# Filler rows for the first-choice row tables in DRAM, and the semaphore count that gates the first expert pass

A Trainium2 kernel in raw Bass, reviewed for correctness before it was run.

## The reference

~~~python
import numpy as np
import jax
import jax.numpy as jnp
def _softmax(x, axis=-1):
    return jax.nn.softmax(x, axis=axis)
def _gelu(x):
    return jax.nn.gelu(x, approximate=True)
def _silu(x):
    return jax.nn.silu(x)
def _sigmoid(x):
    return jax.nn.sigmoid(x)
def _layernorm(x, axis=-1, eps=1e-05):
    m = jnp.mean(x, axis=axis, keepdims=True)
    v = jnp.var(x, axis=axis, keepdims=True)
    return (x - m) / jnp.sqrt(v + eps)
def _scatter_add(tgt, idx, src, axis=0):
    return tgt.at[idx].add(src)
def _segment_sum(src, seg, n):
    return jax.ops.segment_sum(src, seg, n)
kernel_name = 'mk_xattn_ffn_d1_seqx_r4_3fc444'
def setup_inputs(seed: int=0):
    np.random.seed(seed)
    _w = jnp.asarray
    def _rec_inputs():
        import jax
        import jax.numpy as jnp
        _rk = jax.random.key(seed)
        x = -1.394e-06 + 0.9999 * jax.random.normal(jax.random.fold_in(_rk, 1), (128, 128, 256), jnp.float32)
        _lenS = 128 - jax.random.randint(jax.random.fold_in(_rk, 7), (128,), 0, max(1, 128 // 4) + 1, jnp.int32)
        _lenS2 = 128 - jax.random.randint(jax.random.fold_in(_rk, 8), (128,), 0, max(1, 128 // 4) + 1, jnp.int32)
        _ctx_1024P = jax.random.normal(jax.random.fold_in(_rk, 11), (128, 16, 256), jnp.float32)
        _ctx_1024c = jax.random.dirichlet(jax.random.fold_in(_rk, 511), 0.3 * jnp.ones((16,), jnp.float32), (128, 128))
        _ctx_1024t = jnp.einsum('bsk,bkd->bsd', _ctx_1024c, _ctx_1024P)
        _ctx_1024t = _ctx_1024t * jax.lax.rsqrt(jnp.mean(jnp.square(_ctx_1024t)) + 1e-12) * 0.953939
        ctx_1024 = -0.000292821 + 1.00034 * (_ctx_1024t + 0.3 * jax.random.normal(jax.random.fold_in(_rk, 611), (128, 128, 256), jnp.float32))
        return (x, ctx_1024)
    x, ctx_1024 = _rec_inputs()
    def _L0_xattn_setup():
        import jax, jax.numpy as jnp
        import numpy as np
        B, N, T = (2, 512, 512)
        ENC, DEC, HID = (256, 256, 256)
        HEADS = 16
        DH = HID // HEADS
        HALF = DH // 2
        LAMBDA_INIT = 0.8
        key = jax.random.key(seed)
        ks = jax.random.split(key, 9)
        s = 0.02
        return {'encoder_feature': jax.random.normal(ks[0], (B, N, ENC), jnp.float32), 'decoder_feature': jax.random.normal(ks[1], (B, T, DEC), jnp.float32), 'Wq': jax.random.normal(ks[2], (HID, DEC), jnp.float32) * s, 'Wk': jax.random.normal(ks[3], (HID, ENC), jnp.float32) * s, 'Wv': jax.random.normal(ks[4], (HID, ENC), jnp.float32) * s, 'lambda_q1': jax.random.normal(ks[5], (HALF,), jnp.float32) * 0.1, 'lambda_q2': jax.random.normal(ks[6], (HALF,), jnp.float32) * 0.1, 'lambda_k1': jax.random.normal(ks[7], (HALF,), jnp.float32) * 0.1, 'lambda_k2': jax.random.normal(ks[8], (HALF,), jnp.float32) * 0.1}
    _L0_xattn_all = _L0_xattn_setup()
    _L0_xattn_in = {k: v for k, v in _L0_xattn_all.items() if k in ('Wq', 'Wk', 'Wv', 'lambda_q1', 'lambda_q2', 'lambda_k1', 'lambda_k2')}
    del _L0_xattn_all
    def _L0_ffn_setup():
        import jax, jax.numpy as jnp
        import numpy as np
        H = 256
        M = 128
        E = 16
        TOP_K = 2
        SCALE = 2.5
        NORM_TOPK = True
        B, S = (1, 256)
        def _moe(x, gate_w, w_gate, w_up, w_down, ws_gate, ws_up, ws_down):
            T = x.shape[0]
            shared = jax.nn.silu(x @ ws_gate) * (x @ ws_up) @ ws_down
            scores = jax.nn.sigmoid(x.astype(jnp.float32) @ gate_w.T.astype(jnp.float32))
            topk_w, topk_idx = jax.lax.top_k(scores, TOP_K)
            if NORM_TOPK and TOP_K > 1:
                topk_w = topk_w / (topk_w.sum(-1, keepdims=True) + 1e-20)
            topk_w = topk_w * SCALE
            route = jnp.zeros((T, E), topk_w.dtype).at[jnp.arange(T)[:, None], topk_idx].set(topk_w)
            g = jnp.einsum('th,ehm->etm', x, w_gate)
            u = jnp.einsum('th,ehm->etm', x, w_up)
            eo = jnp.einsum('etm,emh->eth', jax.nn.silu(g) * u, w_down)
            routed = jnp.einsum('te,eth->th', route.astype(x.dtype), eo)
            return routed + shared
        key = jax.random.key(seed)
        ks = jax.random.split(key, 8)
        std = 0.02
        return {'hidden_states': jax.random.normal(ks[0], (B, S, H), jnp.float32), 'gate_w': jax.random.normal(ks[1], (E, H), jnp.float32) * std, 'w_gate': jax.random.normal(ks[2], (E, H, M), jnp.float32) * std, 'w_up': jax.random.normal(ks[3], (E, H, M), jnp.float32) * std, 'w_down': jax.random.normal(ks[4], (E, M, H), jnp.float32) * std, 'ws_gate': jax.random.normal(ks[5], (H, M), jnp.float32) * std, 'ws_up': jax.random.normal(ks[6], (H, M), jnp.float32) * std, 'ws_down': jax.random.normal(ks[7], (M, H), jnp.float32) * std}
    _L0_ffn_all = _L0_ffn_setup()
    _L0_ffn_in = {k: v for k, v in _L0_ffn_all.items() if k in ('gate_w', 'w_gate', 'w_up', 'w_down', 'ws_gate', 'ws_up', 'ws_down')}
    del _L0_ffn_all
    return {'x': x, 'ctx_1024': ctx_1024, 'L0_xattn_Wq': _L0_xattn_in['Wq'], 'L0_xattn_Wk': _L0_xattn_in['Wk'], 'L0_xattn_Wv': _L0_xattn_in['Wv'], 'L0_xattn_lambda_q1': _L0_xattn_in['lambda_q1'], 'L0_xattn_lambda_q2': _L0_xattn_in['lambda_q2'], 'L0_xattn_lambda_k1': _L0_xattn_in['lambda_k1'], 'L0_xattn_lambda_k2': _L0_xattn_in['lambda_k2'], 'L0_ffn_gate_w': _L0_ffn_in['gate_w'], 'L0_ffn_w_gate': _L0_ffn_in['w_gate'], 'L0_ffn_w_up': _L0_ffn_in['w_up'], 'L0_ffn_w_down': _L0_ffn_in['w_down'], 'L0_ffn_ws_gate': _L0_ffn_in['ws_gate'], 'L0_ffn_ws_up': _L0_ffn_in['ws_up'], 'L0_ffn_ws_down': _L0_ffn_in['ws_down']}
def reference(x, ctx_1024, L0_xattn_Wq, L0_xattn_Wk, L0_xattn_Wv, L0_xattn_lambda_q1, L0_xattn_lambda_q2, L0_xattn_lambda_k1, L0_xattn_lambda_k2, L0_ffn_gate_w, L0_ffn_w_gate, L0_ffn_w_up, L0_ffn_w_down, L0_ffn_ws_gate, L0_ffn_ws_up, L0_ffn_ws_down):
    import jax
    import jax.numpy as jnp
    def _L0_xattn_ref(encoder_feature, decoder_feature, Wq, Wk, Wv, lambda_q1, lambda_q2, lambda_k1, lambda_k2):
        import jax, jax.numpy as jnp
        import numpy as np
        B, N, T = (2, 512, 512)
        ENC, DEC, HID = (256, 256, 256)
        HEADS = 16
        DH = HID // HEADS
        HALF = DH // 2
        LAMBDA_INIT = 0.8
        b, n, _ = encoder_feature.shape
        _, t, _ = decoder_feature.shape
        hid = Wq.shape[0]
        dh = hid // HEADS
        half = dh // 2
        q = decoder_feature @ Wq.T
        k = encoder_feature @ Wk.T
        v = encoder_feature @ Wv.T
        q = q.reshape(b, t, 2 * HEADS, half).transpose(0, 2, 1, 3)
        k = k.reshape(b, n, 2 * HEADS, half).transpose(0, 2, 1, 3)
        v = v.reshape(b, n, HEADS, dh).transpose(0, 2, 1, 3)
        lam = jnp.exp(jnp.sum(lambda_q1 * lambda_k1)) - jnp.exp(jnp.sum(lambda_q2 * lambda_k2)) + LAMBDA_INIT
        scale = 1.0 / jnp.sqrt(jnp.float32(half))
        att = jax.nn.softmax(jnp.einsum('bhtd,bhnd->bhtn', q, k) * scale, axis=-1)
        att = att.reshape(b, HEADS, 2, t, n)
        att = att[:, :, 0] - lam * att[:, :, 1]
        out = jnp.einsum('bhtn,bhnd->bhtd', att, v)
        return out.transpose(0, 2, 1, 3).reshape(b, t, hid)
    def _L0_ffn_ref(hidden_states, gate_w, w_gate, w_up, w_down, ws_gate, ws_up, ws_down):
        import jax, jax.numpy as jnp
        import numpy as np
        H = 256
        M = 128
        E = 16
        TOP_K = 2
        SCALE = 2.5
        NORM_TOPK = True
        B, S = (1, 256)
        def _moe(x, gate_w, w_gate, w_up, w_down, ws_gate, ws_up, ws_down):
            T = x.shape[0]
            shared = jax.nn.silu(x @ ws_gate) * (x @ ws_up) @ ws_down
            scores = jax.nn.sigmoid(x.astype(jnp.float32) @ gate_w.T.astype(jnp.float32))
            topk_w, topk_idx = jax.lax.top_k(scores, TOP_K)
            if NORM_TOPK and TOP_K > 1:
                topk_w = topk_w / (topk_w.sum(-1, keepdims=True) + 1e-20)
            topk_w = topk_w * SCALE
            route = jnp.zeros((T, E), topk_w.dtype).at[jnp.arange(T)[:, None], topk_idx].set(topk_w)
            g = jnp.einsum('th,ehm->etm', x, w_gate)
            u = jnp.einsum('th,ehm->etm', x, w_up)
            eo = jnp.einsum('etm,emh->eth', jax.nn.silu(g) * u, w_down)
            routed = jnp.einsum('te,eth->th', route.astype(x.dtype), eo)
            return routed + shared
        b, s, h = hidden_states.shape
        x = hidden_states.reshape(-1, h)
        out = _moe(x, gate_w, w_gate, w_up, w_down, ws_gate, ws_up, ws_down)
        return out.reshape(b, s, h)
    x = x + _L0_xattn_ref(ctx_1024, _layernorm(x, axis=-1), L0_xattn_Wq, L0_xattn_Wk, L0_xattn_Wv, L0_xattn_lambda_q1, L0_xattn_lambda_q2, L0_xattn_lambda_k1, L0_xattn_lambda_k2)
    x = x + _L0_ffn_ref(_layernorm(x, axis=-1), L0_ffn_gate_w, L0_ffn_w_gate, L0_ffn_w_up, L0_ffn_w_down, L0_ffn_ws_gate, L0_ffn_ws_up, L0_ffn_ws_down)
    return x
_drawn_inputs = setup_inputs
def setup_inputs(seed=0):
    import zlib
    import numpy as np
    out = dict(_drawn_inputs(seed))
    spreads = {}
    factors = {'L0_xattn_Wq': 6.906,
     'L0_xattn_Wk': 6.917,
     'L0_xattn_lambda_q1': 8.0,
     'L0_xattn_lambda_q2': 8.0,
     'L0_xattn_lambda_k1': 8.0,
     'L0_xattn_lambda_k2': 6.544,
     'L0_ffn_gate_w': 2.865,
     'L0_ffn_w_gate': 2.703,
     'L0_ffn_w_up': 2.671,
     'L0_ffn_w_down': 2.67,
     'L0_ffn_ws_gate': 4.845,
     'L0_ffn_ws_up': 4.754,
     'L0_ffn_ws_down': 4.774}
    for name, (base, spread) in spreads.items():
        noise = np.random.default_rng([zlib.crc32(name.encode()), seed]).standard_normal(out[name].shape)
        drawn = base * np.exp(spread * noise) if base else spread * noise
        out[name] = jnp.asarray(drawn.astype(out[name].dtype))
    for name, factor in factors.items():
        out[name] = (out[name] * factor).astype(out[name].dtype)
    return out
~~~

## The kernel before

This version produced NaN or inf:

~~~text
NonfiniteError: base_dram has 3840 nan elements, 11.71875%
~~~

Parts that the change does not touch are left out, as marked.

~~~python
from contextlib import ExitStack
import concourse.bass as bass
from concourse import mybir
ALU = mybir.AluOpType
ACT = mybir.ActivationFunctionType
AX = mybir.AxisListType
F32 = mybir.dt.float32
BF16 = mybir.dt.bfloat16
F32R = mybir.dt.float32r
U32 = mybir.dt.uint32
I32 = mybir.dt.int32
P = 128
HEADS = 16
SUB = 2 * HEADS
PARTS = 3
ROWS = 48
KROWS = ROWS + 2
CHUNK = 4
NCH = 2 * SUB // CHUNK
SLOT = 32
LAMBDA_INIT = 0.8
EPS = 1e-5
ROUTE_SCALE = 2.5
TOPK = 2
COMBINE_AT = (8, 12, 15)
TURN_AT = (7, 11, 15)
# ... lines 27 to 39 left out
def program(nc, x, ctxT, lq1, lk1, lq2, lk2, wqT, wkT, wvT, gate_wT, w_gu, w_dn, ws_gu, ws_dn, out):
    NB, _, D = x.shape
    NS = NB // 2
    T = NB * P
    E = gate_wT.shape[-1]
    NT = T // P + E
    E2 = TOPK * E
    REG = T + 2 * P
    N_FIRST = E // 2 * REG
    N_SECOND = (NT + E) * P
    DK = D // P
    SHH = SUB // 2
    DH = D // HEADS
    HALF = DH // 2
    SW = 2 * P
    HID = w_dn.shape[0]
    VW = 2 * HEADS * SLOT
    RW = 2 * D + 8
    C_POS, C_E, C_W, C_TOK = 2 * D, 2 * D + 2, 2 * D + 4, 2 * D + 6
    NOWHERE = 1 << 22
    RING = 16
# ... lines 61 to 63 left out
    stack_dram = nc.dram_tensor("stack_dram", (2, 2, 2 * PARTS, 2, 2, HALF, SHH, P), BF16, kind="Internal").ap()
    max_dram = nc.dram_tensor("max_dram", (2, 2, 2, 2, SHH, P), BF16, kind="Internal").ap()
    base_dram = nc.dram_tensor("base_dram", (N_FIRST, D), F32, kind="Internal").ap()
    rows_dram = nc.dram_tensor("rows_dram", (N_FIRST, RW - D), F32, kind="Internal").ap()
    rows2_dram = nc.dram_tensor("rows2_dram", (N_SECOND, RW), F32, kind="Internal").ap()
    out_rows = out.rearrange("b p d -> (b p) d")
    with ExitStack() as st:
        def sb(name, shape, dt=F32):
            return st.enter_context(nc.sbuf_tensor(name, shape, dt))
        def ps(name):
            return st.enter_context(nc.psum_tensor(name, [P, 512], F32))
        def sem(name):
            return st.enter_context(nc.semaphore(name))
# ... lines 77 to 81 left out
        w_gu_sb = sb("w_gu_sb", [P, E, DK, 2 * HID])
        w_dn_sb = sb("w_dn_sb", [P, E, D])
        ws_gu_sb = sb("ws_gu_sb", [P, DK, 2 * HID])
        ws_dn_sb = sb("ws_dn_sb", [P, D])
        w_in = sb("w_in", [P, 3, DK, D])
        gw_sb = sb("gw_sb", [P, DK, E])
        stacks = sb("stacks", [P, max(4 * SHH * SW // 2, RING * RW)])
        tok = [stacks[:, i * RW:(i + 1) * RW] for i in range(RING)]
        def stack(n):
            return stacks.bitcast(BF16)[:, n * SHH * SW:(n + 1) * SHH * SW].rearrange("p (u j t) -> p u j t", u=2, j=SHH)
        q_st, k_st = [stack(0), stack(1)], [stack(2), stack(3)]
        prob = [sb(f"prob{i}", [P, 512]) for i in range(4)]
        qp = sb("qp", [P, PARTS, 512], BF16)
        kp = sb("kp", [P, PARTS, 512], BF16)
        q_rest = sb("q_rest", [P, 512])
        k_rest = sb("k_rest", [P, 512])
        x_in = sb("x_in", [P, 2, D])
        c_in = [sb(f"c_in{i}", [P, DK, SW]) for i in range(2)]
        x_res = [sb(f"x_res{i}", [P, 2, D]) for i in range(2)]
        xn = sb("xn", [P, 2, D])
        xnT = sb("xnT", [P, DK, SW])
        v_sb = [sb(f"v_sb{i}", [P, VW]) for i in range(2)]
        mx = sb("mx", [P, 2, SUB])
        mxp = sb("mxp", [P, 2, 2 * SUB], BF16)
        mxT = [sb(f"mxT{i}", [2 * SUB, P], BF16) for i in range(2)]
        rl = sb("rl", [P, SHH])
        oT = [sb(f"oT{i}", [P, SHH // 8, 2 * P]) for i in range(2)]
        o_sc = [sb(f"o_sc{i}", [P, SHH, DH]) for i in range(2)]
        att = sb("att", [P, SHH // 2, DH])
        x2 = [sb(f"x2_{i}", [P, 2, D]) for i in range(2)]
        rowt = [sb(f"rowt{i}", [P, 2, RW]) for i in range(2)]
        h2T = sb("h2T", [P, DK, SW])
        sh_t = sb("sh_t", [P, SW])
        sh_g = sb("sh_g", [P, SW])
        sh_h = sb("sh_h", [P, SW])
        lam_in = sb("lam_in", [P, 4, HALF])
        lam_p = sb("lam_p", [P, 2, HALF])
        lam_s = sb("lam_s", [P, 2])
        lam_e = sb("lam_e", [P, 2])
        ident = sb("ident", [P, P])
        ident_lam = sb("ident_lam", [P, P])
        identb = sb("identb", [P, P], BF16)
        upper = sb("upper", [P, P], BF16)
        onesb = sb("onesb", [P, P], BF16)
        iota_e = sb("iota_e", [P, E])
        neghalf = sb("neghalf", [P, 2])
        bs1 = sb("bs1", [P, 2, 6])
        mv1 = sb("mv1", [P, 2, 2])
        ve1 = sb("ve1", [P, 2])
        bs2 = sb("bs2", [P, 2, 6])
        mv2 = sb("mv2", [P, 2, 2])
        ve2 = sb("ve2", [P, 2])
        ez = sb("ez", [P, 2 * E])
        ez1 = sb("ez1", [P, 2 * E])
        score = sb("score", [P, 2, E])
        top = sb("top", [P, 2, 8])
        topi = sb("topi", [P, 2, 8], U32)
        hot = sb("hot", [P, 2, TOPK, E], BF16)
        hots = sb("hots", [P, 2, E2], BF16)
        den = sb("den", [P, 2])
        den1 = sb("den1", [P, 2])
        rden = sb("rden", [P, 2])
        number = sb("number", [P, 2])
        no_row = sb("no_row", [P, RW])
        base = sb("base", [P, 2, E2])
        pb = sb("pb", [P, 2, E2])
        hotp = sb("hotp", [P, 2, TOPK, E])
        posi = [sb(f"posi{i}", [P, 2], U32) for i in range(2)]
        first_pos = sb("first_pos", [P, E2])
        sign = sb("sign", [P, E2])
        sign_b = sb("sign_b", [P, E2], BF16)
        count = sb("count", [P, E2])
        upto = sb("upto", [E2, E2])
        tiles_i = sb("tiles_i", [P, E2], I32)
        tiles_s = sb("tiles_s", [P, E2], I32)
        tiles_f = sb("tiles_f", [P, E2])
        turn_r = sb("turn_r", [P, E2])
        far_r = sb("far_r", [P, E2])
        stood = sb("stood", [E2, 3])
        tiles_n, turns, far = stood[:, 0:1], stood[:, 1:2], stood[:, 2:3]
        sums = [sb(f"sums{i}", [P, E]) for i in range(4)]
        delta = sb("delta", [P, E])
        near = [sb(f"near{i}", [P, E]) for i in range(2)]
        near_s = [sb(f"near_s{i}", [P, 1]) for i in range(2)]
        last_t = sb("last_t", [E2, 1])
        twice = sb("twice", [E2, 1])
        of_k = sb("of_k", [E2, TOPK])
        jump = sb("jump", [E2, 1])
        iota_t = sb("iota_t", [E2, NT])
        tile_row = sb("tile_row", [1, NT])
        past = sb("past", [E2, NT])
        expert_tab = sb("expert_tab", [1, TOPK * NT], I32)
        row_f = sb("row_f", [1, TOPK * NT])
        row_g = sb("row_g", [1, TOPK * NT])
        over = sb("over", [1, TOPK * NT])
        row_d = sb("row_d", [1, TOPK * NT])
        row_tab = sb("row_tab", [1, TOPK * NT], I32)
        pad_e = sb("pad_e", [1, E])
        pad_f = sb("pad_f", [1, E2])
        pad_tab = sb("pad_tab", [1, E2], I32)
        rows_T = [sb(f"rows_T{i}", [P, DK * P]) for i in range(4)]
        gate = [sb(f"gate{i}", [P, HID]) for i in range(4)]
        hid = [sb(f"hid{i}", [P, HID]) for i in range(4)]
        hid_T = [sb(f"hid_T{i}", [P, P]) for i in range(4)]
        d_w, d_x, d_c, d_ws, d_we = sem("d_w"), sem("d_x"), sem("d_c"), sem("d_ws"), sem("d_we")
        d_res = [sem(f"d_res{i}") for i in range(2)]
        d_qw, d_kw = sem("d_qw"), sem("d_kw")
        d_stk = [sem(f"d_stk{i}") for i in range(2)]
        d_m = [sem(f"d_m{i}") for i in range(2)]
        d_mw = [sem(f"d_mw{i}") for i in range(2)]
        d_scat = [sem(f"d_scat{i}") for i in range(2)]
        d_pad = sem("d_pad")
        d_row = [[sem(f"d_row{ph}_{i}") for i in range(RING)] for ph in range(TOPK)]
        d_eo = [[sem(f"d_eo{ph}_{i}") for i in range(4)] for ph in range(TOPK)]
        v_tab, p_tab, v_row, v_pad, v_near = sem("v_tab"), sem("p_tab"), sem("v_row"), sem("v_pad"), sem("v_near")
        p_tp, a_tp = [sem("p_tp2"), sem("p_tp3")], [sem("a_tp2"), sem("a_tp3")]
        p_gu, a_gate = [sem("p_gu2"), sem("p_gu3")], [sem("a_gate2"), sem("a_gate3")]
        v_hid, p_hp = [sem("v_hid2"), sem("v_hid3")], [sem("p_hp2"), sem("p_hp3")]
        a_hT, p_eo = [sem("a_hT2"), sem("a_hT3")], [sem("p_eo2"), sem("p_eo3")]
        v_res = [sem("v_res2"), sem("v_res3")]
        g_ones, g_num, g_tok = sem("g_ones"), sem("g_num"), sem("g_tok")
        p_xT, p_v, p_q, p_k = sem("p_xT"), sem("p_v"), sem("p_q"), sem("p_k")
        p_hT, p_lg, p_pf, p_mT = sem("p_hT"), sem("p_lg"), sem("p_pf"), sem("p_mT")
        p_st, p_pv, p_mx, p_o, a_o = sem("p_st"), sem("p_pv"), sem("p_mx"), sem("p_o"), sem("a_o")
        p_su, p_sd = sem("p_su"), sem("p_sd")
        a_x, a_v, a_q, a_k, a_sh = sem("a_x"), sem("a_v"), sem("a_q"), sem("a_k"), sem("a_sh")
        a_h, a_e, a_mT, a_exp, a_lam = sem("a_h"), sem("a_e"), sem("a_mT"), sem("a_exp"), sem("a_lam")
        v_q, v_k, v_red, v_mx, v_s1, v_s2 = (sem("v_q"), sem("v_k"), sem("v_red"), sem("v_mx"), sem("v_s1"),
                                             sem("v_s2"))
        v_mxa, v_ps, v_zero, v_sg, v_sh, v_base = (sem("v_mxa"), sem("v_ps"), sem("v_zero"), sem("v_sg"),
                                                   sem("v_sh"), sem("v_base"))
        v_rl, v_cb, v_b1, v_b2, v_lam = sem("v_rl"), sem("v_cb"), sem("v_b1"), sem("v_b2"), sem("v_lam")
        v_one, v_rt, v_hot, v_pf, v_pos, v_w = sem("v_one"), sem("v_rt"), sem("v_hot"), sem("v_pf"), sem("v_pos"), sem("v_w")
        g_set, g_xn, g_qb, g_qs, g_kb, g_ks = (sem("g_set"), sem("g_xn"), sem("g_qb"), sem("g_qs"),
                                               sem("g_kb"), sem("g_ks"))
        g_att, g_x2, g_h2, g_r1, g_r2 = sem("g_att"), sem("g_x2"), sem("g_h2"), sem("g_r1"), sem("g_r2")
        passed = sem("passed")
        SETUP = 32
        N_W = 8
        Q_RUNS, K_RUNS = ((0, 0, 3), (3, 0, 2), (5, 0, 1)), ((0, 0, 2), (2, 0, 2), (4, 0, 1), (5, 2, 1))
        PW_Q, PW_K = len(Q_RUNS) * 16, len(K_RUNS) * 16
        STK = 4 * 16
        MR = 2 * 16
        SCAT = 4 * 16
        ROW = (2 * 16, 16)
        TAB_COUNT, TAB_TILES, TAB_PAST = 2, 6, 21
        RT = 11
        first, lo, hi, end = -4, 4, NS - 4, NS + 2
        def wait(eng, sem, inc, s, j=0, last=None, plain=False):
            if s.k is None:
                v = inc * s.off + j
                if last is not None:
                    v = min(v, inc * last)
                if v > 0:
                    eng.wait_ge(sem, v)
            else:
                eng.wait_ge(sem, s.k * (s.unroll * inc) + (inc * s.off + j))
                if plain or eng.engine in (mybir.EngineType.SP, mybir.EngineType.Pool):
                    eng.sem_inc(passed, 1)
        def wait_par(eng, sems, inc, s):
            ring = len(sems)
            v = inc * (s.off // ring + 1)
            if s.k is None:
                if v > 0:
                    eng.wait_ge(sems[s.off % ring], v)
            else:
                eng.wait_ge(sems[s.off % ring], s.k * (inc * s.unroll // ring) + v)
                if eng.engine in (mybir.EngineType.SP, mybir.EngineType.Pool):
                    eng.sem_inc(passed, 1)
        def pipeline(eng, body, first, lo, hi, end, unroll):
            for it in range(first, lo):
                body(Step(None, it))
            with eng.Fori(0, (hi - lo) // unroll) as k:
                for off in range(unroll):
                    body(Step(k, lo + off, unroll))
            for it in range(hi, end):
                body(Step(None, it))
        def steps(eng, body):
            pipeline(eng, body, first, lo, hi, end, 2)
        NT_HI = 16 + (NT - 23) // 16 * 16
        def tiles(eng, body):
            pipeline(eng, body, -8, 16, NT_HI, NT + 2, 16)
        def load(eng, entry, most):
            return nc.values_load(entry, engines=(eng.engine,), min_val=0, max_val=most,
                                  skip_runtime_bounds_check_because="VectorE clamps the tables' entries")
        def pad_rows(eng, i):
            eng.wait_ge(v_pad, 1)
            for e in range(E if i else 0):
                r = load(eng, pad_tab[0:1, e:e + 1], N_FIRST - P)
                eng.dma_start(rows_dram[bass.ds(r, P), :], no_row[:, D:RW]).then_inc(d_pad, 16)
            for e in range(E, E if i else E2):
                r = load(eng, pad_tab[0:1, e:e + 1], N_SECOND - P)
                eng.dma_start(rows2_dram[bass.ds(r, P), :], no_row[:, :]).then_inc(d_pad, 16)
        block = st.enter_context(nc.Block())
        @block.sync
        def _(sp):
            sp.dma_start(x_in[:, :, :], x_g[0]).then_inc(d_x, 16)
            sp.dma_start(c_in[0][:, :, :], ctxT[0]).then_inc(d_c, 16)
            for n, src in enumerate((wqT, wkT, wvT)):
                sp.dma_start(w_in[:, n, :, :], src).then_inc(d_w, 16)
            sp.dma_start(gw_sb[:, :, :], gate_wT).then_inc(d_w, 16)
            for n, src in enumerate((lq1, lq2, lk1, lk2)):
                sp.dma_start(lam_in[:, n, :], src.partition_broadcast(P)).then_inc(d_w, 16)
            def put_parts(s, n, part, landed):
                for u in range(2):
                    wait(sp, d_stk[u], STK, s, -STK)
                for r, first, m in (Q_RUNS, K_RUNS)[n]:
                    sp.dma_start(stack_dram[s.par(), n, r:r + m].rearrange("r h u d j t -> (d j) (r h u) t"),
                                 part[:, first:first + m, :].rearrange("p r (v t) -> p (r v) t", t=P)).then_inc(landed, 16)
            def load_stacks(s, u):
                p = s.par()
                for n, buf in ((0, q_st[p]), (1, k_st[p])):
                    for h in range(2):
                        sp.dma_start(buf[64 * h:64 * h + ROWS, u, :, :].rearrange("p j t -> p (j t)"), stack_dram[p, n, :, h, u].rearrange("r d j t -> r d (j t)")).then_inc(d_stk[u], 16)
            def max_out(s, u):
                wait(sp, a_mT, 2, s, u + 1)
                wait(sp, d_m[u], MR, s, -MR)
                sp.dma_start(max_dram[s.par(), u].rearrange("r h j t -> (r h j) t"), mxT[u][:, :]).then_inc(d_mw[u], 16)
            def max_in(s, u):
                p = s.par()
                wait(sp, d_mw[u], 16, s, 16)
                for h in range(2):
                    row = 64 * h + ROWS
                    sp.dma_start(q_st[p][row:row + 2, u, :, :], max_dram[p, u, :, h]).then_inc(d_m[u], 16)
            def step(it):
                a, b, n2, d, xs = it.plus(3), it.plus(1), it.plus(2), it.plus(-1), it.plus(4)
                p = it.par()
                if it.k is None and it.off == -3:
                    sp.dma_start(ws_gu_sb[:, :, :], ws_gu).then_inc(d_ws, 16)
                    sp.dma_start(ws_dn_sb[:, :], ws_dn).then_inc(d_ws, 16)
                if b.is_in(0, NS):
                    wait(sp, p_st, NCH, it)
                    load_stacks(b, 1)
                if it.is_in(0, NS):
                    max_out(it, 1)
                    max_in(it, 1)
                if a.is_in(1, NS):
                    wait(sp, p_v, 1, b, 1)
                    sp.dma_start(c_in[1 - p][:, :, :],
                                 ctxT[bass.ds(a.idx(), 1)].rearrange("g p k t -> (g p) k t")).then_inc(d_c, 16)
                if xs.is_in(1, NS):
                    wait(sp, g_xn, 2, xs)
                    sp.dma_start(x_in[:, :, :],
                                 x_g[bass.ds(xs.idx(), 1)].rearrange("g p u d -> (g p) u d")).then_inc(d_x, 16)
                if b.is_in(0, NS):
                    wait(sp, g_x2, 4, it, 0)
                    sp.dma_start(x_res[1 - p][:, :, :],
                                 x_g[bass.ds(b.idx(), 1)].rearrange("g p u d -> (g p) u d")).then_inc(d_res[1 - p], 16)
                if n2.is_in(0, NS):
                    wait(sp, p_st, NCH, it, NCH // 2)
                    wait(sp, d_qw, PW_Q, n2, PW_Q)
                    wait(sp, d_kw, PW_K, n2, PW_K)
                    if n2.k is None and n2.off < 2:
                        sp.wait_ge(g_ones, n2.off + 1)
                    load_stacks(n2, 0)
                if b.is_in(0, NS):
                    max_out(b, 0)
                if a.is_in(0, NS):
                    wait(sp, g_qs, 1, a, 1)
                    put_parts(a, 0, qp, d_qw)
                if b.is_in(0, NS):
                    max_in(b, 0)
                if a.is_in(0, NS):
                    wait(sp, g_ks, 1, a, 1)
                    put_parts(a, 1, kp, d_kw)
                if it.k is None and 0 <= it.off < lo:
                    e = slice(it.off * E // lo, (it.off + 1) * E // lo)
                    sp.dma_start(w_gu_sb[:, e], w_gu[:, e]).then_inc(d_we, 16)
                    sp.dma_start(w_dn_sb[:, e, :], w_dn[:, e]).then_inc(d_we, 16)
            steps(sp, step)
            pad_rows(sp, 0)
            sp.wait_ge(d_pad, 16 * E2)
            for i in range(2):
                sp.wait_ge(d_scat[i], SCAT * (NS // 2))
            sp.wait_ge(v_row, 2)
            sp.wait_ge(p_st, NCH * NS)
            sp.wait_ge(p_mx, NCH * NS)
            def tile(ph, j):
                t = j.plus(8)
                if t.is_in(0, NT):
                    wait_par(sp, d_eo[ph], 16, t.plus(-RING))
                    r = load(sp, row_tab[0:1, bass.ds(t.plus(ph * NT).idx(), 1)], (N_FIRST, N_SECOND)[ph] - P)
                    row, landed = tok[t.off % RING], d_row[ph][t.off % RING]
                    if ph == 0:
                        sp.dma_start(row[:, D:RW], rows_dram[bass.ds(r, P), :]).then_inc(landed, 16)
                        sp.dma_start(row[:, 0:D], base_dram[bass.ds(r, P), :]).then_inc(landed, 16)
                    else:
                        sp.dma_start(row[:, :], rows2_dram[bass.ds(r, P), :]).then_inc(landed, 16)
            for ph in range(TOPK):
                tiles(sp, lambda j: tile(ph, j))
                for i in range(4):
                    sp.wait_ge(d_eo[ph][i], 16 * (NT // 4))
        @block.tensor
        def _(pe):
            pe.wait_ge(d_w, 16 * N_W)
            pe.wait_ge(g_set, SETUP)
            pe.wait_ge(v_lam, 5)
            M0, M1 = ms_ps
            OT, TO = o_ps
            def scores(s, k, i):
                u, c = divmod(k, NCH // 2)
                h, p, j = c // 4, s.par(), CHUNK * (c % 4) + i
                return pe.matmul(st_ps[k % 2][:, i * P:(i + 1) * P], k_st[p][64 * h:64 * h + KROWS, u, j, :],
                                 q_st[p][64 * h:64 * h + KROWS, u, j, :], start=True, stop=True)
            def maxima(s, k, i):
                u, c = divmod(k ^ 4, NCH // 2)
                h, p, j = c // 4, s.par(), CHUNK * (c % 4) + i
                return pe.matmul(mx_ps[k % 2][:, i * P:(i + 1) * P], q_st[p][64 * h:64 * h + ROWS, u, j, :],
                                 k_st[p][64 * h:64 * h + ROWS, u, j, :], start=True, stop=True)
            def both(it, b, k, do_c, do_b):
                u = k // (NCH // 2)
                if do_b:
                    if k % (NCH // 2) == 0:
                        wait(pe, d_stk[u], STK, b, STK)
                    wait(pe, v_red, NCH, b, k - 1)
                if do_c and k % (NCH // 2) == 0:
                    wait(pe, d_m[u], MR, it, MR)
                for i in range(CHUNK):
                    if do_b:
                        mm = maxima(b, k, i)
                        if i == CHUNK - 1:
                            mm.then_inc(p_mx, 1)
                    if do_c:
                        mm = scores(it, k, i)
                        if i == CHUNK - 1:
                            mm.then_inc(p_st, 1)
            def attend(s, k):
                for kk in (k, k + 1):
                    u, c = divmod(kk, NCH // 2)
                    if kk == 0:
                        wait(pe, a_v, 1, s, 1)
                    if kk % 4 == 0:
                        wait(pe, a_o, 4, s, kk // 4)
                    gg = kk // 2 % 2
                    for i in range(2):
                        g = 2 * (kk % 2) + i
                        mm = pe.matmul(OT[SLOT * g:SLOT * (g + 1), gg * SW:(gg + 1) * SW],
                                       v_sb[s.par()][:, (u * HEADS + 2 * c + i) * SLOT:(u * HEADS + 2 * c + i + 1) * SLOT],
                                       prob[kk % 4][:, i * SW:(i + 1) * SW], start=True, stop=True)
                    mm.then_inc(p_pv, 1)
            def turn_out(s, h):
                wait(pe, a_o, 4, s, h + 1)
                wait(pe, v_cb, 4, s, h)
                for gg in range(2):
                    for i in range(2):
                        out_ps, src = TO[:, (2 * gg + i) * P:(2 * gg + i + 1) * P], oT[h % 2][:, gg, i * P:(i + 1) * P]
                        if i == 0:
                            mm = pe.transpose(out_ps, src, ident[:, :])
                        else:
                            mm = pe.matmul(out_ps, src, ident_lam[:, :], start=True, stop=True)
                mm.then_inc(p_o, 1)
            def turn_max(s, u, bank):
                wait(pe, v_mx, 2, s, u + 1, plain=True)
                pe.transpose(bank.bitcast(BF16)[0:2 * SUB, 0:P], mxp[:, u, :], identb[:, :]).then_inc(p_mT, 1)
            def turn(src, bank, done):
                for u in range(2):
                    for h in range(DK):
                        mm = pe.transpose(bank[:, h * SW + u * P:h * SW + (u + 1) * P], src[:, u, h * P:(h + 1) * P],
                                          ident[:, :])
                mm.then_inc(done, 1)
            def project(n, src, bank, m):
                for h in range(DK):
                    mm = pe.matmul(bank[:, m * SW:(m + 1) * SW], w_in[:, n, h, m * P:(m + 1) * P], src[:, h, :],
                                   start=(h == 0), stop=(h == DK - 1))
                return mm
            def value(s, u):
                for h in range(DK):
                    mm = pe.matmul(M0[:, u * SW:(u + 1) * SW], c_in[s.par()][:, h, u * P:(u + 1) * P], w_in[:, 2, h, :],
                                   start=(h == 0), stop=(h == DK - 1))
                return mm
            def side(it, k):
                a, b, d, r = it.plus(3), it.plus(1), it.plus(-1), it.plus(-2)
                do_a, do_b, do_c, do_d, do_r = (s.is_in(0, NS) for s in (a, b, it, d, r))
                early = r.k is None and r.off < 0
                if k in (0, 1) and do_r:
                    if k == 0:
                        if r.k is None and r.off == 0:
                            pe.wait_ge(d_ws, 32)
                        wait(pe, a_h, 1, r, 1)
                    for h in range(DK):
                        mm = pe.matmul(M1[:, k * SW:(k + 1) * SW], ws_gu_sb[:, h, k * HID:(k + 1) * HID], h2T[:, h, :],
                                       start=(h == 0), stop=(h == DK - 1))
                    if k == 1:
                        mm.then_inc(p_su, 1)
                if k == 1 and do_c:
                    wait(pe, a_e, 1, r, 1)
                    if early:
                        wait(pe, v_k, 1, a, 0)
                    turn_max(it, 1, M0)
                if k in (2, 4) and do_b:
                    if k == 2:
                        wait(pe, a_mT, 2, it, 2)
                        if early:
                            wait(pe, v_k, 1, a, 0)
                            wait(pe, d_c, 16, b, 16)
                    mm = value(b, (2, 4).index(k))
                    if k == 4:
                        mm.then_inc(p_v, 1)
                if k == 5 and do_a:
                    wait(pe, g_xn, 2, a, 2)
                    wait(pe, v_sh, 1, r, 1)
                    if early:
                        wait(pe, a_mT, 2, it, 1)
                        wait(pe, v_q, 1, a, 0)
                    turn(xn, M1, p_xT)
                if k == 6 and do_r:
                    wait(pe, v_sh, 1, r, 1)
                    wait(pe, a_v, 1, b, 1, last=NS)
                    if not do_b:
                        wait(pe, a_mT, 2, it, 2, last=NS)
                        wait(pe, a_e, 1, r, 1)
                    for u in range(2):
                        mm = pe.matmul(M0[:, u * D:(u + 1) * D], sh_h[:, u * P:(u + 1) * P], ws_dn_sb[:, :], start=True,
                                       stop=True)
                    mm.then_inc(p_sd, 1)
                if k == 8 and do_r:
                    wait(pe, v_base, 1, r, 1)
                    wait(pe, v_hot, 1, r, 1)
                    flat = hots[:, :, :].rearrange("p u e -> p (u e)")
                    pe.matmul(M0[:, 0:2 * E2], upper[:, :], flat, start=True, stop=True)
                    pe.matmul(M0[:, 2 * E2:4 * E2], onesb[:, :], flat, start=True, stop=True).then_inc(p_pf, 1)
                if k in (8, 9) and do_a:
                    if k == 8:
                        wait(pe, a_x, 1, a, 1)
                    mm = project(0, xnT, M1, k - 8)
                    if k == 9:
                        mm.then_inc(p_q, 1)
                if k in (10, 12) and do_a:
                    if k == 10:
                        wait(pe, v_pf, 1, r, 1)
                        if early:
                            wait(pe, v_k, 1, a, 0)
                            wait(pe, a_v, 1, b, 1)
                            wait(pe, a_mT, 2, it, 2)
                        wait(pe, d_c, 16, a, 16)
                    mm = project(1, c_in[a.par()], M0, (10, 12).index(k))
                    if k == 12:
                        mm.then_inc(p_k, 1)
                if k == 11 and do_b:
                    wait(pe, v_q, 1, a, 1, last=NS)
                    if not do_a:
                        wait(pe, v_sh, 1, r, 1)
                    turn_max(b, 0, M1)
                if k == 13 and do_d:
                    wait(pe, g_h2, 2, d, 2)
                    wait(pe, a_mT, 2, b, 1, last=NS)
                    wait(pe, v_q, 1, a, 1, last=NS)
                    if not do_a:
                        wait(pe, v_sh, 1, r, 1)
                    for u in range(2):
                        for h in range(DK):
                            mm = pe.transpose(M1[:, h * SW + u * P:h * SW + (u + 1) * P],
                                              rowt[d.par()][:, u, D + h * P:D + (h + 1) * P], ident[:, :])
                    mm.then_inc(p_hT, 1)
                if k == 15 and do_d:
                    wait(pe, a_h, 1, d, 1)
                    wait(pe, v_k, 1, a, 1, last=NS)
                    wait(pe, v_pf, 1, r, 1)
                    if early:
                        wait(pe, a_v, 1, b, 1)
                        wait(pe, a_mT, 2, it, 2)
                    for u in range(2):
# ... lines 544 to 586 left out
            def expert_of(ph, t):
                if (ph, t.k is None, t.off) not in held:
                    held[ph, t.k is None, t.off] = load(pe, expert_tab[0:1, bass.ds(t.plus(ph * NT).idx(), 1)], E - 1)
                return held[ph, t.k is None, t.off]
            def tile(ph, j):
# ... lines 592 to 604 left out
                if t.is_in(0, NT):
                    wait(pe, a_tp[ph], 1, t, 1)
                    wait(pe, v_hid[ph], 1, t, -1)
                    for h in range(DK):
                        mm = pe.matmul(gu_ps[t.off % 2][:, 0:2 * HID], rows_T[t.off % 4][:, h * P:(h + 1) * P],
                                       w_gu_sb[:, bass.ds(up, 1), h, :].rearrange("p e n -> p (e n)"), start=(h == 0),
                                       stop=(h == DK - 1))
                    mm.then_inc(p_gu[ph], 1)
# ... lines 613 to 618 left out
                if t.is_in(0, NT):
                    wait(pe, a_hT[ph], 1, t, 1)
                    wait(pe, v_res[ph], 1, t, -1)
                    pe.matmul(eo_ps[t.off % 2][:, 0:D], hid_T[t.off % 4][:, :],
                              w_dn_sb[:, bass.ds(down, 1), :].rearrange("p e n -> p (e n)"), start=True,
                              stop=True).then_inc(p_eo[ph], 1)
            for ph in range(TOPK):
# ... lines 626 to 947 left out
        def _(gp):
            g = nc.gpsimd
            n = 0
            for ins in ([g.memset(ident[:, :], 0.0), g.memset(identb[:, :], 0.0), g.memset(upper[:, :], 1.0),
                         g.memset(onesb[:, :], 1.0), g.memset(neghalf[:, :], -0.5), g.memset(no_row[:, :], 0.0),
                         g.memset(upto[:, :], 1.0), g.memset(of_k[:, 0:1], 0.0), g.memset(of_k[:, 1:2], 1.0),
                         g.memset(sign[:, E:E2], 1.0), g.memset(turn_r[:, E:E2], 0.0), g.memset(far_r[:, E:E2], 0.0),
# ... lines 955 to 985 left out
            g.iota(number[:, :], pattern=[[P, 2]], base=0, channel_multiplier=1,
                   allow_small_or_imprecise_dtypes=True).then_inc(g_set, 1)
            g.memset(no_row[:, C_POS:C_POS + 2], float(NOWHERE)).then_inc(g_set, 1)
            g.iota(no_row.bitcast(U32)[:, C_TOK:C_TOK + 1], pattern=[[0, 1]], base=T,
                   channel_multiplier=0).then_inc(g_set, 1)
            assert n + 4 + 13 == SETUP - 1
# ... lines 992 to 1031 left out
            def scatter(s, u, part):
# ... lines 1033 to 1037 left out
                wait(gp, g_tok, 1, s, 1)
                at = bass.IndirectOffsetOnAxis(ap=posi[p][:, u:u + 1], axis=0)
                if part == 0:
                    g.indirect_dma_start(base_dram[:, :], at, rowt[p][:, u, 0:D], None).then_inc(d_scat[p], 16)
                else:
                    g.indirect_dma_start(rows_dram[:, :], at, rowt[p][:, u, D:RW], None).then_inc(d_scat[p], 16)
# ... lines 1044 to 1076 left out
            def tile(ph, j):
                t = j.plus(-2)
                if t.is_in(0, NT):
# ... lines 1080 to 1082 left out
                    if ph == 0:
                        wait(gp, v_near, 3, t, 3)
                        g.indirect_dma_start(rows2_dram[:, :], bass.IndirectOffsetOnAxis(
                            ap=row.bitcast(U32)[:, C_POS:C_POS + 1], axis=0), row[:, :], None,
                            bounds_check=N_SECOND - 1, oob_is_err=False).then_inc(d_eo[ph][t.off % 4], 16)
                    else:
                        g.indirect_dma_start(out_rows, bass.IndirectOffsetOnAxis(
                            ap=row.bitcast(U32)[:, C_TOK:C_TOK + 1], axis=0), row[:, 0:D], None,
                            bounds_check=T - 1, oob_is_err=False).then_inc(d_eo[ph][t.off % 4], 16)
            for ph in range(TOPK):
                tiles(gp, lambda j: tile(ph, j))
def kernel(x, ctx_1024, L0_xattn_Wq, L0_xattn_Wk, L0_xattn_Wv, L0_xattn_lambda_q1, L0_xattn_lambda_q2,
# ... lines 1095 to 1122 left out
    for name, a in laid.items():
        a = np.ascontiguousarray(a)
        arrays["in_" + name] = a
        args[name] = nc.dram_tensor("in_" + name, a.shape, mybir.dt.from_np(a.dtype), kind="ExternalInput").ap()
    out = nc.dram_tensor("out", x.shape, F32, kind="ExternalOutput").ap()
# ... lines 1128 to 1131 left out
~~~

## The change

Each expert's token rows in DRAM are read back in whole tiles of 128, so the rows after an expert's last token must hold defined data. The first-choice table is split into `rows_dram` (normalised input, position, expert, weight, token) and `base_dram` (the running sum to which the expert output is added). The change writes the filler `no_row[:, 0:D]` into `base_dram` at the same offset where `rows_dram` already gets `no_row[:, D:RW]`. It raises the SP engine's `d_pad` wait to cover the extra transfers.

~~~diff
--- before.py
+++ after.py
@@ -268,8 +268,9 @@
             eng.wait_ge(v_pad, 1)
             for e in range(E if i else 0):
                 r = load(eng, pad_tab[0:1, e:e + 1], N_FIRST - P)
                 eng.dma_start(rows_dram[bass.ds(r, P), :], no_row[:, D:RW]).then_inc(d_pad, 16)
+                eng.dma_start(base_dram[bass.ds(r, P), :], no_row[:, 0:D]).then_inc(d_pad, 16)
             for e in range(E, E if i else E2):
                 r = load(eng, pad_tab[0:1, e:e + 1], N_SECOND - P)
                 eng.dma_start(rows2_dram[bass.ds(r, P), :], no_row[:, :]).then_inc(d_pad, 16)
         block = st.enter_context(nc.Block())
@@ -349,9 +350,9 @@
                     sp.dma_start(w_gu_sb[:, e], w_gu[:, e]).then_inc(d_we, 16)
                     sp.dma_start(w_dn_sb[:, e, :], w_dn[:, e]).then_inc(d_we, 16)
             steps(sp, step)
             pad_rows(sp, 0)
-            sp.wait_ge(d_pad, 16 * E2)
+            sp.wait_ge(d_pad, 16 * 3 * E)
             for i in range(2):
                 sp.wait_ge(d_scat[i], SCAT * (NS // 2))
             sp.wait_ge(v_row, 2)
             sp.wait_ge(p_st, NCH * NS)
~~~

## The check

The check is the build for the chip, then a run in the instruction-level simulator with its race detector on. The run must end, and the outputs must be finite and agree with the reference within bounds. The ways it can end:

A. it passes
B. a data race: two accesses to the same memory (SBUF, PSUM or DRAM) that nothing orders, a PSUM bank conflict among them
C. a semaphore race: a wait that different increments can meet, or an increment or clear that is not ordered with a wait and can change what the wait sees
D. deadlock or hang: instructions wait on each other for ever, whether the build finds the cycle, the simulator stops, or the run times out
E. NaN or inf turns up in an output or on the way
F. wrong values: finite, but they differ from the reference by more than the check allows
G. a read of memory that was never written or still holds another tile's data, or an access out of bounds
H. the build refuses the kernel: no space, an operand or instruction that the hardware rules do not allow, or a check of the builder such as low-precision accumulation
I. the chip stops the program with an error

## The review, before the run

**What the earlier error says.** 3840 elements are 11.71875% of 32768, which is one `[128, 256]` read of `base_dram`. 3840 / 256 = 15 rows. A partly filled tile therefore read 15 rows past an expert's tokens. `rows_dram` is read first at the same `r` and did not complain, because its filler existed. The new line gives `base_dram` the same cover.

**Coverage.** The filler is P rows from `pad_tab[e]`. A partial tile lacks at most 127 rows, so one block suffices. `REG = T + 2 * P` for each pair of experts matches two regions growing towards each other. Their counts sum to at most T, leaving P filler rows each, so filler cannot land on tokens. `base_dram` and `rows_dram` both have N_FIRST rows and take the same positions `posi`, so what holds for one holds for the other. The bound `N_FIRST - P` also suits both.

**Semaphore count.** With `i` set, the first loop runs E = 16 times and now issues two DMAs, so 32. With `i == 0`, the second loop covers E..E2-1, so 16. The total is 48 × 16 = 768, and the wait is `16 * 3 * E` = 768. It is the full total, so no subset of increments from the two issuing engines can meet it early. The old wait of 512 would have been loose, and it was changed. The second caller of `pad_rows` is not shown, but the old count of 2E already passed with one such call. A hidden second wait on `d_pad` would be the danger; none appears in the visible code.

**Reader after writer.** SP reads `base_dram` only after the `d_pad` wait and after both `d_scat` waits of `SCAT * (NS // 2)`. Four scatters per step fit SCAT = 64. Filler and token rows have both landed before the first tile load.

**Filler against scatter (least trust).** The `base_dram` filler waits only on `v_pad`, so the last Pool scatters into `base_dram` may still be in flight. The addresses are disjoint by the region argument. Only a detector that treats an indirect write as the whole tensor would object. `rows_dram` appears to have the same pattern, and the earlier run got past that stage without a report. Successive scatters into one table would also clash under such a rule.

**Source data.** `no_row` is memset to 0.0 in full; the later writes touch only C_POS and C_TOK, all at or above 2D = 512. Columns 0:D stay zero. SP already sent `no_row[:, :]` to `rows2_dram` behind the same `v_pad` wait, so reading 0:D needs no new ordering. Shapes are `[128, 256]` F32 on both sides, so there is no cast.

**Effect on values.** A filler row has zero input and zero base, so its expert result is finite. Its position is built on NOWHERE = 1 << 22, far above N_SECOND - 1 = 20479, so `bounds_check` drops it. In the second pass C_TOK = T is above `T - 1` and is dropped too.

**Surplus tiles.** NT = 144, and some tiles have no tokens. The names `over`, `row_g` and `row_d` suggest a select that redirects them, but that code is hidden. Both first-pass tables use the same `r`, so the change adds no asymmetry. A fault there would be older and not yet reached.

**Ring and tail.** `tok` has 16 slots, reused behind `wait_par(sp, d_eo[ph], 16, t.plus(-RING))`. The closing waits are 144 / 4 = 36 increments on each of four semaphores, and all 144 tiles feed them. `NT_HI` = 128, so loop trips reach tile 135, inside the table. The change does not touch these.

**Hang and build.** Sixteen more plain DMAs reuse an already loaded register, as the phase-0 `tile` does. They wait on nothing new.

**Residual risk.** The earlier run stopped early in the first expert pass. The rest of that pass, the second pass and the final comparison are unproven by it.

A 0.75, B 0.07, C 0.02, D 0.02, E 0.04, F 0.06, G 0.02, H 0.01, I 0.01.

Forecast: A.

## The result

The version failed with a semaphore race.

~~~text
SemaphoreRace: Pool (I-14752) increments semaphore 150:d_eo0_0 from 16 to 32 and is not ordered after SP (I-959)'s wait for it >= 16, which can be met by Pool (I-14728) (incremented it to 16) and also by this update: on hardware the wait may pass after either.
~~~

## The repair

A later version passed the same check. Against the failing version:

~~~diff
--- before.py
+++ after.py
@@ -186,19 +186,19 @@
         d_w, d_x, d_c, d_ws, d_we = sem("d_w"), sem("d_x"), sem("d_c"), sem("d_ws"), sem("d_we")
         d_res = [sem(f"d_res{i}") for i in range(2)]
         d_qw, d_kw = sem("d_qw"), sem("d_kw")
         d_stk = [sem(f"d_stk{i}") for i in range(2)]
         d_m = [sem(f"d_m{i}") for i in range(2)]
         d_mw = [sem(f"d_mw{i}") for i in range(2)]
         d_scat = [sem(f"d_scat{i}") for i in range(2)]
         d_pad = sem("d_pad")
         d_row = [[sem(f"d_row{ph}_{i}") for i in range(RING)] for ph in range(TOPK)]
-        d_eo = [[sem(f"d_eo{ph}_{i}") for i in range(4)] for ph in range(TOPK)]
+        d_eo = [sem(f"d_eo{i}") for i in range(RING)]
         v_tab, p_tab, v_row, v_pad, v_near = sem("v_tab"), sem("p_tab"), sem("v_row"), sem("v_pad"), sem("v_near")
         p_tp, a_tp = [sem("p_tp2"), sem("p_tp3")], [sem("a_tp2"), sem("a_tp3")]
         p_gu, a_gate = [sem("p_gu2"), sem("p_gu3")], [sem("a_gate2"), sem("a_gate3")]
         v_hid, p_hp = [sem("v_hid2"), sem("v_hid3")], [sem("p_hp2"), sem("p_hp3")]
         a_hT, p_eo = [sem("a_hT2"), sem("a_hT3")], [sem("p_eo2"), sem("p_eo3")]
         v_res = [sem("v_res2"), sem("v_res3")]
         g_ones, g_num, g_tok = sem("g_ones"), sem("g_num"), sem("g_tok")
         p_xT, p_v, p_q, p_k = sem("p_xT"), sem("p_v"), sem("p_q"), sem("p_k")
         p_hT, p_lg, p_pf, p_mT = sem("p_hT"), sem("p_lg"), sem("p_pf"), sem("p_mT")
@@ -354,30 +354,30 @@
             sp.wait_ge(d_pad, 16 * 3 * E)
             for i in range(2):
                 sp.wait_ge(d_scat[i], SCAT * (NS // 2))
             sp.wait_ge(v_row, 2)
             sp.wait_ge(p_st, NCH * NS)
             sp.wait_ge(p_mx, NCH * NS)
             def tile(ph, j):
                 t = j.plus(8)
                 if t.is_in(0, NT):
-                    wait_par(sp, d_eo[ph], 16, t.plus(-RING))
+                    wait_par(sp, d_eo, 16, t.plus(ph * NT - RING))
                     r = load(sp, row_tab[0:1, bass.ds(t.plus(ph * NT).idx(), 1)], (N_FIRST, N_SECOND)[ph] - P)
                     row, landed = tok[t.off % RING], d_row[ph][t.off % RING]
                     if ph == 0:
                         sp.dma_start(row[:, D:RW], rows_dram[bass.ds(r, P), :]).then_inc(landed, 16)
                         sp.dma_start(row[:, 0:D], base_dram[bass.ds(r, P), :]).then_inc(landed, 16)
                     else:
                         sp.dma_start(row[:, :], rows2_dram[bass.ds(r, P), :]).then_inc(landed, 16)
             for ph in range(TOPK):
                 tiles(sp, lambda j: tile(ph, j))
-                for i in range(4):
-                    sp.wait_ge(d_eo[ph][i], 16 * (NT // 4))
+                for i in range(RING):
+                    sp.wait_ge(d_eo[i], 16 * (ph + 1) * (NT // RING))
         @block.tensor
         def _(pe):
             pe.wait_ge(d_w, 16 * N_W)
             pe.wait_ge(g_set, SETUP)
             pe.wait_ge(v_lam, 5)
             M0, M1 = ms_ps
             OT, TO = o_ps
             def scores(s, k, i):
                 u, c = divmod(k, NCH // 2)
@@ -1079,23 +1079,23 @@
                 t = j.plus(-2)
                 if t.is_in(0, NT):
                     row = tok[t.off % RING]
                     wait_par(gp, d_row[ph], ROW[ph], t)
                     wait(gp, v_res[ph], 1, t, 1)
                     if ph == 0:
                         wait(gp, v_near, 3, t, 3)
                         g.indirect_dma_start(rows2_dram[:, :], bass.IndirectOffsetOnAxis(
                             ap=row.bitcast(U32)[:, C_POS:C_POS + 1], axis=0), row[:, :], None,
-                            bounds_check=N_SECOND - 1, oob_is_err=False).then_inc(d_eo[ph][t.off % 4], 16)
+                            bounds_check=N_SECOND - 1, oob_is_err=False).then_inc(d_eo[t.off % RING], 16)
                     else:
                         g.indirect_dma_start(out_rows, bass.IndirectOffsetOnAxis(
                             ap=row.bitcast(U32)[:, C_TOK:C_TOK + 1], axis=0), row[:, 0:D], None,
-                            bounds_check=T - 1, oob_is_err=False).then_inc(d_eo[ph][t.off % 4], 16)
+                            bounds_check=T - 1, oob_is_err=False).then_inc(d_eo[t.off % RING], 16)
             for ph in range(TOPK):
                 tiles(gp, lambda j: tile(ph, j))
 def kernel(x, ctx_1024, L0_xattn_Wq, L0_xattn_Wk, L0_xattn_Wv, L0_xattn_lambda_q1, L0_xattn_lambda_q2,
            L0_xattn_lambda_k1, L0_xattn_lambda_k2, L0_ffn_gate_w, L0_ffn_w_gate, L0_ffn_w_up, L0_ffn_w_down,
            L0_ffn_ws_gate, L0_ffn_ws_up, L0_ffn_ws_down):
     import numpy as np
     import concourse.bacc as bacc
     from concourse.bass_utils import run_bass_kernel_spmd
     def contract_rows(w):
~~~

## Why

**The fault.** The Pool engine's scatter of tile t increments `d_eo[ph][t.off % 4]`, so only four semaphores serve a ring of 16 row buffers. On the SP side, `wait_par(sp, d_eo[ph], 16, t.plus(-RING))` must show that tile t-16 has left `tok[t.off % RING]` before the next load overwrites it. `wait_par` waits on `sems[s.off % ring]` for `inc * (s.off // ring + 1)`, and here `ring` is 4.

**The arithmetic.** For SP tiles 0 to 15 the shifted offset is negative and the value is 0 or less, so nothing is waited for. Tile 16 has shifted offset 0 and waits for `d_eo0_0 >= 16`. No other visible SP wait on that semaphore has the value 16: tile 20 asks for 32, and the closing wait asks for 576.

On Pool, tiles 0, 4, 8 and 12 all increment `d_eo0_0`. In code order tile 0 takes it to 16 and tile 4 takes it from 16 to 32. So the message's I-959 is SP's wait for tile 16, I-14728 is the scatter of tile 0, and I-14752 is the scatter of tile 4.

**Why nothing orders them.** Pool's tile 4 waits for its own load, `wait_par(gp, d_row[ph], ROW[ph], t)`, and for `v_res` and `v_near`. SP issues the load of tile 4 at j = -4, before it reaches tile 16 at j = 8. The load of tile 4 therefore needs nothing that follows the wait, and the message says that nothing else orders the scatter after it. Up to three scatters share the semaphore while SP waits for one of them, and increments of tile 4 can stand in for increments of tile 0. Every later trip, and the second pass, has the same pattern.

The lines with `d_eo` are unchanged from the earlier version, which stopped first on the NaN. The change to `pad_rows` and to the `d_pad` wait did not cause the race.

**The repair.** `d_eo = [sem(f"d_eo{i}") for i in range(RING)]` with `.then_inc(d_eo[t.off % RING], 16)` gives each buffer its own semaphore. SP's tile 16 still waits for `d_eo0 >= 16`, and the next increment of that semaphore is Pool's tile 16. That scatter waits for `d_row[0][0] >= 64`, which needs the loads SP issues after its wait. Wait and next increment are now ordered, so this is a cure and not a silenced check.

The rest of the repair is bookkeeping for one list shared by both passes. `t.plus(ph * NT - RING)` continues the count: NT = 144 is a multiple of 16, so the slot stays `t % 16`, and tile 0 of the second pass waits for 16 × 9 = 144. The closing waits ask for `16 * (ph + 1) * (NT // RING)`, which is 144 and then 288.

The ordering itself does not need the sharing; two lists of 16 would order each pass as well (not run). If semaphores are numbered in the order of declaration from the printed 150, `passed` is 243 in the failing version. Two lists would push it to 267, past the 256 that the Trainium skill's overview gives, while one list ends at 251. That numbering is an inference.

**Not settled.** The failing run does not show that every NaN was gone. The later version passed with `sp.wait_ge(d_pad, 16 * 3 * E)` still in place, so the added filler is compatible with a pass. No run shows corrupted rows from this race.

## On a chip

It can do harm: the Trainium skill's page "DMA: Bandwidth & Descriptors" says a transfer's 16 units come from engines that finish independently, and reports stale data when two transfers in flight share one semaphore. Eight engines that have finished both tile 0 and tile 4 already make 16, so SP could load tile 16 into `tok[0]` while other engines still read tile 0 from it. This rests on that page and the code; no chip run is shown.

## The review in hindsight

The step that went wrong is: "`tok` has 16 slots, reused behind `wait_par(sp, d_eo[ph], 16, t.plus(-RING))`. The closing waits are 144 / 4 = 36 increments on each of four semaphores, and all 144 tiles feed them." The wait was named as proof of safe reuse, and only the final totals were counted. It was assumed that an intermediate value identifies one tile.

The review had applied the right test to `d_pad`: "no subset of increments from the two issuing engines can meet it early". For the same test on `d_eo` the possible suppliers could be listed from visible lines, though Pool's own waits (lines 1080 to 1082) were left out. The modulus was 4 in `.then_inc(d_eo[ph][t.off % 4], 16)` against `RING = 16`, and the first wait, for 16, has tiles 0, 4 and 8 as possible suppliers.

"The change does not touch these" closed the matter too early. The same review noted that the earlier run had stopped in the first expert pass, so the ring's first reuse was still unproven. C was given 0.02.

The parts on the filler's coverage and the 768 count hold up.

## What to carry to other kernels

For every wait on a DMA semaphore below its final total, list all the transfers that may be in flight on that semaphore. If their increments can reach the value before a transfer that the wait is meant to cover has supplied all of its own, the wait does not prove that this transfer is done. Give each slot of a buffer ring its own semaphore, and check that the next increment on it depends on something issued after the wait. When a change removes an early failure, check the unchanged code behind it just as closely, because that code may not have been run yet.
